# A change to a kernel

A Trainium2 kernel in Tile for eight cores. Each change is traced through the code before it is run; then its result is given, and at the end why.

## The inputs

From the reference program:

~~~python
kernel_name = 'mk_decoder_preln_d1_seqx_r4_526f86'
~~~

The reference program's inputs, by name, type and shape, before any split over the cores:

~~~text
x: bfloat16 [4, 512, 512]
ctx_2048: bfloat16 [4, 512, 512]
L0_attn_Wq: bfloat16 [512, 512]
L0_attn_Wk: bfloat16 [128, 512]
L0_attn_Wv: bfloat16 [128, 512]
L0_attn_Wo: bfloat16 [512, 512]
L0_ffn_w_gate: bfloat16 [2048, 512]
L0_ffn_w_up: bfloat16 [2048, 512]
L0_ffn_w_down: bfloat16 [512, 2048]
~~~

## The kernel

This version passes the check below.

~~~python
import numpy as np
from concourse import bass, mybir
from concourse.masks import make_identity
BF = mybir.dt.bfloat16
F32 = mybir.dt.float32
F16 = mybir.dt.float16
ACT = mybir.ActivationFunctionType
ALU = mybir.AluOpType
AX = mybir.AxisListType
MANUAL = {mybir.EngineType.SP}
GROUPS = [list(range(8))]
NEG = -1e30
MAGIC = 1536.0
EPS = 1e-5
def input_shard_spec():
    c8 = ("core_a", "core_b", "hbm")
    return {
        "x": (("core_a", "core_b"), None, None),
        "ctx_2048": (("core_a", "core_b"), None, None),
        "L0_ffn_w_gate": (c8, None),
        "L0_ffn_w_up": (c8, None),
        "L0_ffn_w_down": (None, c8),
    }
def kernel(tc, ins, outs):
    nc = tc.nc
    out = outs[0]
    V, S, G, T_ = nc.vector, nc.scalar, nc.gpsimd, nc.tensor
    from contextlib import ExitStack
    with ExitStack() as es:
        cp = es.enter_context(tc.sbuf_pool(name="const", bufs=1))
        wk = es.enter_context(tc.sbuf_pool(name="work", bufs=2))
        w1 = es.enter_context(tc.sbuf_pool(name="work1", bufs=1))
        pp = es.enter_context(tc.sbuf_pool(name="probs", bufs=5))
        ps_x = es.enter_context(tc.psum_pool(name="ps_x", bufs=3))
        ps_s = es.enter_context(tc.psum_pool(name="ps_s", bufs=2))
        ps_o = es.enter_context(tc.psum_pool(name="ps_o", bufs=1))
        xn = cp.tile([128, 4, 512], BF, name="xn")
        for t in range(4):
            (nc.sync if t % 2 == 0 else nc.scalar).dma_start(
                out=xn[:, t], in_=ins["x"][0, t * 128:(t + 1) * 128, :])
        wnat = {}
        for n, q in (("L0_attn_Wk", nc.scalar), ("L0_attn_Wq", nc.sync), ("L0_attn_Wv", nc.scalar)):
            o = ins[n].shape[0]
            wnat[n] = cp.tile([128, o // 128, 512], BF, name=n)
            q.dma_start(out=wnat[n][:], in_=ins[n][:, :].rearrange("(t p) i -> p t i", p=128))
        fw = cp.tile([128, 3, 1024], BF, name="fw")
        nc.scalar.dma_start(out=fw[:, 0].rearrange("p (t i) -> p t i", t=2),
                            in_=ins["L0_ffn_w_gate"][:, :].rearrange("(t p) i -> p t i", p=128))
        nc.sync.dma_start(out=fw[:, 1].rearrange("p (t i) -> p t i", t=2),
                          in_=ins["L0_ffn_w_up"][:, :].rearrange("(t p) i -> p t i", p=128))
        nc.scalar.dma_start(out=fw[:, 2].rearrange("p (t i) -> p t i", t=4),
                            in_=ins["L0_ffn_w_down"][:, :].rearrange("(t p) i -> p t i", p=128))
        wo = cp.tile([128, 4, 512], BF, name="wo")
        nc.sync.dma_start(out=wo[:], in_=ins["L0_attn_Wo"][:, :].rearrange("(t p) i -> p t i", p=128))
        pid = nc.partition_id()
        par = pid % 2
        xo = cp.tile([128, 2, 512], BF, name="xo")
        co = cp.tile([128, 2, 512], BF, name="co")
        for dst, src in ((xo, ins["x"]), (co, ins["ctx_2048"])):
            v = src[0, :, :].rearrange("(t s w p) f -> s w p t f", t=2, s=2, w=2)
            for s in range(2):
                nc.sync.dma_start(out=dst[64 * s:64 * s + 64, :, :], in_=v[s, bass.ds(par, 1)])
        coz = cp.tile([128, 2, 2, 512], BF, name="coz")
        vc = ins["ctx_2048"][0, :, :].rearrange("(t s w p) f -> s w p t f", t=2, s=2, w=2)
        for s in range(2):
            nc.sync.dma_start(out=coz[64 * s:64 * s + 64, :, s, :], in_=vc[s, bass.ds(par, 1)])
        ident = cp.tile([128, 128], BF, name="ident")
        make_identity(nc, ident[:])
        nhalf = cp.tile([128, 1], F32, name="nhalf")
        G.memset(nhalf[:], -0.5)
        warm = cp.tile([128, 1], F32, name="warm")
        S.activation(warm[:], nhalf[:], ACT.Exp)
        wkT = cp.tile([128, 4, 8, 32], BF, name="wkT")
        V.memset(wkT[:].rearrange("p k g d -> p (k g) d").bitcast(F32)[:, :, 8:16], 0.0)
        wqT = cp.tile([128, 4, 4, 8, 32], BF, name="wqT")
        V.memset(wqT[:].rearrange("p k j g d -> p (k j g) d").bitcast(F32)[:, :, 8:16], 0.0)
        def layernorm_stats(src, n, tag):
            st = wk.tile([128, n, 6], F32, name="st" + tag)
            mv = wk.tile([128, n, 2], F32, name="mv" + tag)
            rs = wk.tile([128, n], F32, name="rs" + tag)
            for t in range(n):
                V.bn_stats(st[:, t], src(t))
                V.bn_aggr(mv[:, t], st[:, t])
            V.tensor_scalar(rs[:], mv[:, :, 1], EPS, None, ALU.add)
            G.tensor_tensor(rs[:], rs[:], nhalf[:], ALU.pow)
            return mv, rs
        xl = xn
        xlT = cp.tile([128, 4, 512], BF, name="xlT")
        ident16 = cp.tile([128, 128], F16, name="ident16")
        V.tensor_copy(ident16[:], ident[:])
        ones = cp.tile([128, 128], F32, name="ones")
        V.memset(ones[:], 1.0)
        ones_b = cp.tile([128, 128], BF, name="ones_b")
        V.memset(ones_b[:], 1.0)
        qT = [cp.tile([128, 4, 4, 64], BF, name="qT%d" % s) for s in range(2)]
        kT = [cp.tile([128, 4, 512], BF, name="kT%d" % s) for s in range(2)]
        own = xlT[:].rearrange("p k (t w q) -> p k t w q", t=4, w=2)
        def qk(s):
            pm = ps_x.tile([128, 512], F32, name="x")
            for k in range(4):
                T_.matmul(pm[:], wkT[:, k, 4 * s:4 * s + 4, :], xlT[:, k, :], start=(k == 0), stop=False)
            T_.matmul(pm[:], e16[:].rearrange("p c d -> p (c d)"), onerow[:], start=False, stop=True)
            for c in range(4):
                if c % 2:
                    V.tensor_scalar(kT[s][:, c], pm[:], cm[:, c:c + 1], None, ALU.mult)
                else:
                    S.activation(kT[s][:, c], pm[:], ACT.Copy, scale=cm[:, c:c + 1])
            yield
            pm = ps_s.tile([128, 4, 4, 64], F32, name="s")
            for jj in range(4):
                for k in range(4):
                    T_.matmul(pm[:, jj], wqT[:, k, jj, 4 * s:4 * s + 4, :], own[:, k, :, bass.ds(par, 1), :],
                              start=(k == 0), stop=(k == 3))
                if jj % 2:
                    (V.tensor_copy if jj == 1 else S.copy)(
                        qT[s][:, :, jj - 1:jj + 1, :].rearrange("p t j q -> p j t q"), pm[:, jj - 1:jj + 1])
                yield
        woT = cp.tile([128, 4, 512], BF, name="woT")
        def v_and_rest():
            pm = ps_x.tile([128, 4, 128], F32, name="x")
            for t in range(4):
                for k in range(4):
                    T_.matmul(pm[:, t], xlT[:, k, t * 128:(t + 1) * 128], wvT[:, k], start=(k == 0), stop=(k == 3))
            S.copy(vp[:, :, :, 0:16], pm[:].rearrange("p t (g d) -> p t g d", d=16))
            yield
            for T in range(2):
                pt = ps_s.tile([128, 4, 128], BF, name="s")
                for nb in range(4):
                    T_.transpose(pt[:, nb], co[:, T, nb * 128:(nb + 1) * 128], ident[:])
                S.copy(vT[:, T, :, :, 0:64], pt[:].rearrange("p n (h c) -> p n h c", h=2))
                yield
            for k in range(4):
                pt = ps_s.tile([128, 4, 128], BF, name="s")
                for ob in range(4):
                    T_.transpose(pt[:, ob], wo[:, ob, k * 128:(k + 1) * 128], ident[:])
                S.copy(woT[:, k].rearrange("p (b o) -> p b o", b=4), pt[:])
                yield
        def max_pass(T, s, res):
            for t2 in range(2):
                t = 2 * T + t2
                W = (t + 1) * 128
                npk = 2 if t < 2 else 1
                for jp0 in range(0, 2, npk):
                    for c in range(4):
                        st = ps_x.tile([128, npk, W], F32, name="x")
                        for i in range(npk):
                            T_.matmul(st[:, i], qT[s][:, t, 2 * (jp0 + i):2 * (jp0 + i) + 2, :],
                                      kT[s][:, c, 0:W], start=True, stop=(T == 1))
                            if T == 0:
                                T_.matmul(st[:, i, W - 128:W], sel[:, 0:2, :], mk, start=False, stop=True)
                        if T == 0:
                            V.tensor_reduce(mxh[T][:, s, t2, jp0:jp0 + npk, c, 16], st[:], axis=AX.X,
                                            op=ALU.max, negate=True)
                        else:
                            jk = wk.tile([128, 512], BF, name="jk")
                            V.tensor_tensor_reduce(jk[:, 0:W], st[:, 0], mq[:, 512 - W:512], -1.0, 3e38,
                                                   ALU.add, ALU.min, mxh[T][:, s, t2, jp0, c, 16:17])
                        yield
            q2 = wk.tile([128, 2, 4, 64], BF, name="q2_%d" % s)
            pt = ps_x.tile([128, 4, 128], BF, name="x")
            for t2 in range(2):
                for jp in range(2):
                    T_.transpose(pt[:, t2 * 2 + jp], mxh[T][:, s, t2, jp].rearrange("p c d -> p (c d)"), ident[:])
            V.tensor_tensor(q2[:].rearrange("p t j q -> p (t j q)"), pt[:].rearrange("p a b -> p (a b)"),
                            qT[s][:, 2 * T:2 * T + 2].rearrange("p t j q -> p (t j q)"), ALU.add)
            res[s] = q2
            yield
        def exp_pass(T, s, res, on):
            q2 = res[s]
            ot = ps_o.tile([128, 4, 4, 17], F32, name="o")
            state = {"first": True}
            last = 2 * T + 1
            def pv(k, cs, pr):
                for i, c in enumerate(cs):
                    g = 4 * s + c
                    for j in range(4):
                        if k < last:
                            T_.matmul(ot[:, c, j, :], pr[:, i, j * 128:j * 128 + 128], vp[:, k, g, :],
                                      start=state["first"], stop=False, skip_group_check=True)
                        else:
                            T_.matmul(ot[64:128, c, j, :], pr[:, i, j * 64:j * 64 + 64], vp[:, k, g, :],
                                      start=False, stop=True, skip_group_check=True)
                        state["first"] = False
            pend = []
            for k in range(2 * T + 2):
                for c0 in range(0, 4, 2):
                    cs = (c0, c0 + 1)
                    ks = slice(k * 128, (k + 1) * 128)
                    st = ps_s.tile([128, 2, 512], F32, name="s")
                    pr = pp.tile([128, 2, 512], BF, name="p")
                    if k < last:
                        sv = st[:].rearrange("p i (j t q) -> p i j t q", j=4, t=2)
                        for i, c in enumerate(cs):
                            T_.matmul(sv[:, i], kT[s][:, c, ks], q2[:].rearrange("p t j q -> p j t q"),
                                      start=True, stop=(k < last - 1))
                        for i in range(2 if k == last - 1 else 0):
                            T_.matmul(sv[:, i, :, 0, :], mk, sel[:], start=False, stop=True)
                        S.activation(pr[:], st[:], ACT.Exp, scale=0.25)
                    else:
                        for i, c in enumerate(cs):
                            T_.matmul(st[:, i, 0:256], kT[s][:, c, ks], q2[:, 1], start=True, stop=False)
                        for i in range(2):
                            T_.matmul(st[:, i, 0:256], mk, sel[:], start=False, stop=True)
                        S.activation(pr[:, :, 0:256], st[:, :, 0:256], ACT.Exp, scale=0.25)
                    pend.append((k, cs, pr))
                    yield
                    if len(pend) > 1:
                        pv(*pend.pop(0))
                        yield
            while pend:
                pv(*pend.pop(0))
                yield
            ov = ot[:].rearrange("p c j d -> p (c j) d")
            rr = wk.tile([128, 16], F32, name="rr")
            V.reciprocal(rr[:], ov[:, :, 16])
            V.tensor_tensor(on[:, s * 256:(s + 1) * 256].rearrange("p (a d) -> p a d", d=16), ov[:, :, 0:16],
                            rr[:].unsqueeze(2).to_broadcast([128, 16, 16]), ALU.mult)
            yield
        x3 = cp.tile([128, 2, 512], F32, name="x3")
        def cross(T, on):
            pt = ps_x.tile([128, 4, 128], BF, name="x")
            for k in range(4):
                T_.transpose(pt[:, k], on[:, k * 128:(k + 1) * 128], ident[:])
            oT = wk.tile([128, 4, 128], BF, name="oT")
            S.copy(oT[:], pt[:])
            yield
            pm = ps_x.tile([128, 512], F32, name="x")
            for k in range(4):
                T_.matmul(pm[:], oT[:, k], woT[:, k], start=(k == 0), stop=(k == 3))
            x2 = wk.tile([128, 512], F32, name="x2")
            V.tensor_tensor(x2[:], pm[:], xo[:, T], ALU.add)
            mv, rs = layernorm_stats(lambda _: x2[:], 1, "b")
            qx = wk.tile([128, 512], BF, name="qx")
            V.tensor_scalar(qx[:], x2[:], mv[:, 0, 0:1], rs[:, 0:1], ALU.subtract, ALU.mult)
            yield
            nm = wk.tile([128, 2, 4], F32, name="nm")
            dg = w1.tile([128, 2, 4, 128], BF, name="dg")
            for mb in range(4):
                sts = [ps_x.tile([128, 512], F32, name="x") for _ in range(2)]
                for hh in range(2):
                    T_.matmul(sts[hh][:], qx[:, mb * 128:(mb + 1) * 128], coz[:, T, hh, :], start=True, stop=True)
                for hh in range(2):
                    V.tensor_reduce(nm[:, hh, mb:mb + 1], sts[hh][:], axis=AX.X, op=ALU.max, negate=True)
                    V.tensor_scalar(dg[:, hh, mb], ident[:], nm[:, hh, mb:mb + 1], None, ALU.mult)
                yield
            rn = wk.tile([128, 4, 2, 64], BF, name="rn")
            def normalise(hh, ot):
                rx = wk.tile([128, 4], F32, name="rx")
                V.reciprocal(rx[:], ot[:, :, 64])
                V.tensor_tensor(rn[:, :, hh], ot[:, :, 0:64], rx[:].unsqueeze(2).to_broadcast([128, 4, 64]), ALU.mult)
            def pv(ot, hh, nb, pr):
                for mb in range(4):
                    T_.matmul(ot[:, mb], pr[:, mb * 128:mb * 128 + 128], vT[:, T, nb, hh],
                              start=(nb == 0 and mb == 0), stop=(nb == 3), skip_group_check=True)
            if T == 0:
                ots = [ps_x.tile([128, 4, 65], F32, name="x") for _ in range(2)]
                prev = None
                for nb in range(5):
                    if nb < 4:
                        pr = pp.tile([128, 2, 512], BF, name="p")
                        st = ps_s.tile([128, 2, 512], F32, name="s")
                        for hh in range(2):
                            T_.matmul(st[:, hh], coz[:, T, hh, nb * 128:(nb + 1) * 128], qx[:], start=True, stop=False)
                        for hh in range(2):
                            T_.matmul(st[:, hh], ones_b[:], dg[:, hh], start=False, stop=True)
                        S.activation(pr[:], st[:], ACT.Exp, scale=0.125)
                        yield
                    if nb > 0:
                        for hh in range(2):
                            pv(ots[hh], hh, nb - 1, prev[:, hh])
                        yield
                    prev = pr
                for hh in range(2):
                    normalise(hh, ots[hh])
                yield
            else:
                pend = []
                for hh in range(2):
                    ot = ps_o.tile([128, 4, 65], F32, name="o")
                    for nb in range(4):
                        st = ps_x.tile([128, 512], F32, name="x")
                        T_.matmul(st[:], coz[:, T, hh, nb * 128:(nb + 1) * 128], qx[:], start=True, stop=False)
                        T_.matmul(st[:], ones_b[:], dg[:, hh], start=False, stop=True)
                        pr = pp.tile([128, 2, 512], BF, name="p")
                        S.activation(pr[:, 0], st[:], ACT.Exp, scale=0.125)
                        pend.append((ot, hh, nb, pr[:, 0]))
                        if len(pend) > 2:
                            pv(*pend.pop(0))
                        yield
                    while pend:
                        pv(*pend.pop(0))
                    normalise(hh, ot)
                yield
            pt = ps_x.tile([128, 4, 128], BF, name="x")
            for mb in range(4):
                T_.transpose(pt[:, mb], rn[:, mb].rearrange("p h c -> p (h c)"), ident[:])
            V.tensor_tensor(x3[:, T], x2[:], pt[:].rearrange("p a b -> p (a b)"), ALU.add)
            yield
        wq_all = cp.tile([128, 3, 8, 1024], BF, name="wq_all")
        fwT = cp.tile([128, 3, 1024], BF, name="fwT")
        asum = cp.tile([128, 4], F32, name="asum")
        G.memset(asum[:], 0.0)
        tot_all = cp.tile([128, 8, 4], F32, name="tot_all")
        wsc = cp.tile([128, 4], F32, name="wsc")
        mgc = cp.tile([128, 1], F32, name="mgc")
        G.memset(mgc[:], MAGIC)
        junk = w1.tile([128, 1024], BF, name="junk")
        def w_abs(m):
            S.activation(junk[:], fw[:, m], ACT.Abs, accum_out=asum[:, m:m + 1])
        def w_sum():
            pm = ps_x.tile([128, 4], F32, name="x")
            T_.matmul(pm[:], ones[:], asum[:], start=True, stop=True)
            tot = cp.tile([128, 4], F32, name="tot")
            V.tensor_copy(tot[:], pm[:])
            with tc.collective(replica_groups=GROUPS, shared_outs=[tot_all[:]], sems=1, stream="tot") as cc:
                (recv,) = cc.sems
                inc = cc.remote_dma_broadcast_einops(tot_all[:], tot[:], remote_sem=recv, repeat="R p f -> S p R f")
                cc.wait_inc(recv, inc, acquire=[tot_all[:]])
            yield
        rws = cp.tile([128, 4], F32, name="rws")
        def w_ternary():
            V.tensor_reduce(wsc[:], tot_all[:].rearrange("p r f -> p f r"), axis=AX.X, op=ALU.add)
            V.tensor_scalar(wsc[:], wsc[:], 1.0 / 1048576.0, EPS, ALU.mult, ALU.add)
            V.reciprocal(rws[:], wsc[:])
            yield
            for m in range(3):
                pt = ps_s.tile([128, 8, 128], BF, name="s")
                for i in range(8):
                    c0 = (i % 2) * 512 + i // 2 * 128 if m < 2 else (i % 4) * 256 + i // 4 * 128
                    T_.transpose(pt[:, i], fw[:, m, c0:c0 + 128], ident[:])
                t16 = w1.tile([128, 1024], F16, name="t16")
                S.activation(t16[:], pt[:].rearrange("p a b -> p (a b)"), ACT.Identity, scale=rws[:, m:m + 1],
                             bias=mgc[:])
                t1 = w1.tile([128, 1024], BF, name="t1")
                V.tensor_scalar(t1[:], t16[:], -MAGIC, 1.0, ALU.add, ALU.min)
                V.tensor_scalar(fwT[:, m], t1[:], -1.0, None, ALU.max)
                with tc.collective(replica_groups=GROUPS, shared_outs=[wq_all[:, m]], sems=1, stream="w%d" % m) as cc:
                    (recv,) = cc.sems
                    inc = cc.remote_dma_broadcast_einops(wq_all[:, m], fwT[:, m], remote_sem=recv,
                                                         repeat="R p f -> S p R f")
                    cc.wait_inc(recv, inc, acquire=[wq_all[:, m]])
                yield
        def ffn(T):
            mv, rs = layernorm_stats(lambda _: x3[:, T], 1, "c")
            xc = w1.tile([128, 512], F32, name="xc")
            V.tensor_scalar(xc[:], x3[:, T], mv[:, 0, 0:1], None, ALU.subtract)
            sc = wk.tile([128, 8], F32, name="sc")
            V.tensor_reduce(sc[:, 0:1], xc[:], axis=AX.X, op=ALU.max, apply_absolute_value=True)
            V.tensor_scalar(sc[:, 1:2], sc[:, 0:1], rs[:], 1.0 / 127.0, ALU.mult, ALU.mult)
            V.tensor_scalar(sc[:, 1:2], sc[:, 1:2], EPS, None, ALU.add)
            V.reciprocal(sc[:, 2:3], sc[:, 1:2])
            V.tensor_tensor(sc[:, 2:3], sc[:, 2:3], rs[:], ALU.mult)
            xq = wk.tile([128, 512], F16, name="xq")
            V.tensor_scalar(xq[:], xc[:], sc[:, 2:3], MAGIC, ALU.mult, ALU.add)
            V.tensor_scalar(sc[:, 3:4], sc[:, 1:2], wsc[:, 0:1], 0.5, ALU.mult, ALU.mult)
            V.scalar_tensor_tensor(sc[:, 4:5], sc[:, 1:2], wsc[:, 1:2], sc[:, 3:4], ALU.mult, ALU.mult)
            yield
            pt = ps_x.tile([128, 4, 128], F16, name="x")
            for k in range(4):
                T_.transpose(pt[:, k], xq[:, k * 128:(k + 1) * 128], ident16[:])
            xqT = wk.tile([128, 4, 128], BF, name="xqT")
            V.tensor_scalar(xqT[:], pt[:], -MAGIC, 127.0, ALU.add, ALU.min)
            yield
            h = wk.tile([128, 4, 512], BF, name="h")
            am = wk.tile([128, 4], F32, name="am")
            for oc in range(4):
                gu = []
                st2 = ps_s.tile([128, 2, 512], F32, name="s")
                for m in range(2):
                    st = st2[:, m]
                    w = wq_all[:, m].rearrange("p r (k o) -> p k r o", k=4)
                    for k in range(4):
                        T_.matmul(st, xqT[:, k], w[:, k, 2 * oc:2 * oc + 2, :], start=(k == 0), stop=(k == 3))
                    gu.append(st)
                th = w1.tile([128, 512], F32, name="th")
                S.activation(th[:], gu[0], ACT.Tanh, scale=sc[:, 3:4])
                a = wk.tile([128, 512], F32, name="a")
                V.scalar_tensor_tensor(a[:], th[:], 1.0, gu[0], ALU.add, ALU.mult)
                V.scalar_tensor_tensor(h[:, oc], a[:], sc[:, 4:5], gu[1], ALU.mult, ALU.mult)
                V.tensor_reduce(am[:, oc:oc + 1], h[:, oc], axis=AX.X, op=ALU.max, apply_absolute_value=True)
                yield
            V.tensor_reduce(sc[:, 5:6], am[:], axis=AX.X, op=ALU.max)
            V.tensor_scalar(sc[:, 6:7], sc[:, 5:6], 1.0 / 127.0, EPS, ALU.mult, ALU.add)
            V.reciprocal(sc[:, 7:8], sc[:, 6:7])
            dsc = wk.tile([128, 1], F32, name="dsc")
            V.tensor_scalar(dsc[:], sc[:, 6:7], wsc[:, 2:3], None, ALU.mult)
            hqT = wk.tile([128, 16, 128], BF, name="hqT")
            pms = [ps_o.tile([128, 256], F32, name="o"), ps_x.tile([128, 256], F32, name="x")]
            def down(hf, oc):
                for i in range(oc * 4, oc * 4 + 4):
                    w0 = (i % 2) * 512 + hf * 256
                    T_.matmul(pms[hf][:], hqT[:, i], wq_all[:, 2, i // 2, w0:w0 + 256], start=(i == 0), stop=(i == 15))
            for oc in range(5):
                if oc < 4:
                    hq = wk.tile([128, 512], F16, name="hq")
                    V.tensor_scalar(hq[:], h[:, oc], sc[:, 7:8], MAGIC, ALU.mult, ALU.add)
                    pt = ps_x.tile([128, 4, 128], F16, name="x")
                    for k in range(4):
                        T_.transpose(pt[:, k], hq[:, k * 128:(k + 1) * 128], ident16[:])
                    V.tensor_scalar(hqT[:, oc * 4:oc * 4 + 4], pt[:], -MAGIC, 127.0, ALU.add, ALU.min)
                if oc > 0:
                    down(0, oc - 1)
                yield
            y = wk.tile([128, 512], BF, name="y")
            ov = out[:, :, :].rearrange("b (t s w p) f -> t s p b w f", t=2, s=2, w=2)
            for hf in range(2):
                f = slice(hf * 256, hf * 256 + 256)
                for oc in range(4 if hf else 0):
                    down(1, oc)
                V.scalar_tensor_tensor(y[:, f], pms[hf][:], dsc[:], x3[:, T, f], ALU.mult, ALU.add)
                if T == 0:
                    ya = w1.tile([128, 8, 256], BF, name="ya%d" % hf)[:]
                else:
                    ya = (wo[:] if hf else fw[:, 0:2]).rearrange("p m (a f) -> p (m a) f", f=256)
                with tc.collective(replica_groups=GROUPS, shared_outs=[ya], sems=1, stream="y%d%d" % (T, hf)) as cc:
                    (recv,) = cc.sems
                    inc = cc.remote_dma_broadcast_einops(ya, y[:, f], remote_sem=recv, repeat="R p f -> S p R f")
                    cc.wait_inc(recv, inc, acquire=[ya])
                yv = ya.rearrange("p (b w) f -> p b w f", w=2)
                for s in range(2):
                    for w in range(2):
                        (nc.sync if s == 0 else nc.scalar).dma_start(out=ov[T, s][:, :, w, f],
                                                                     in_=yv[64 * s:64 * s + 64, :, w, :])
            yield
        def run(*streams):
            while True:
                for i, (g, n) in enumerate(streams):
                    for _ in range(n):
                        try:
                            next(g)
                        except StopIteration:
                            if i == 0:
                                return
                            break
        def step(g, n):
            for _ in range(n):
                next(g)
        def seq(*gens):
            for g in gens:
                yield from g
        on = [wk.tile([128, 512], BF, name="on") for _ in range(2)]
        q2a, q2b = {}, {}
        with tc.manual_schedule(engines={mybir.EngineType.PE, mybir.EngineType.Activation}):
            pt = ps_x.tile([128, 4, 128], BF, name="x")
            for k in range(4):
                T_.transpose(pt[:, k], wnat["L0_attn_Wk"][:, 0, k * 128:(k + 1) * 128], ident[:])
            S.copy(wkT[:, :, :, 0:16], pt[:].rearrange("p k (g d) -> p k g d", d=16))
            for t in range(4):
                mv, rs = layernorm_stats(lambda _: xn[:, t], 1, "a%d" % t)
                V.tensor_scalar(xl[:, t], xn[:, t], mv[:, 0, 0:1], rs[:], ALU.subtract, ALU.mult)
                pt = ps_s.tile([128, 4, 128], BF, name="s")
                for k in range(4):
                    T_.transpose(pt[:, k], xl[:, t, k * 128:(k + 1) * 128], ident[:])
                V.tensor_copy(xlT[:, :, t * 128:(t + 1) * 128], pt[:])
            cm = cp.tile([128, 4], F32, name="cm")
            G.memset(cm[:], 0.0)
            for c in range(4):
                G.memset(cm[32 * c:32 * c + 32, c:c + 1], 1.0)
            e16 = cp.tile([1, 4, 32], BF, name="e16")
            onerow = cp.tile([1, 512], BF, name="onerow")
            G.memset(e16[:], 0.0)
            G.memset(e16[:, :, 16:17], 1.0)
            G.memset(onerow[:], 1.0)
            mxh = [cp.tile([128, 2, 2, 2, 4, 32], BF, name="mxh%d" % T) for T in range(2)]
            for T in range(2):
                G.memset(mxh[T][:].rearrange("p a b c d e -> p (a b c d e)").bitcast(F32), 0.0)
            bq = cp.tile([128, 192], BF, name="bq")
            mq = cp.tile([128, 512], BF, name="mq")
            G.memset(bq[:].bitcast(F32), 0.0)
            for i in range(2):
                v = bq[64 * i:64 * i + 64]
                G.affine_select(out=v, in_=v, compare_op=ALU.is_ge, fill=NEG, base=64,
                                pattern=[[-1, 192]], channel_multiplier=1)
            G.memset(mq[:].bitcast(F32), 0.0)
            G.tensor_copy(mq[:, 384:512], bq[:, bass.ds(64 - par * 64, 128)])
            mk = mq[:, 384:512]
            sel = cp.tile([128, 4, 64], BF, name="sel")
            G.tensor_copy(sel[:], ident[:, 0:64].unsqueeze(1).to_broadcast([128, 4, 64]))
            vp = cp.tile([128, 4, 8, 17], BF, name="vp")
            G.memset(vp[:, :, :, 16:17], 1.0)
            vT = cp.tile([128, 2, 4, 2, 65], BF, name="vT")
            G.memset(vT[:, :, :, :, 64:65], 1.0)
            for hh in range(2):
                for T in range(2):
                    G.memset(coz[64 - 64 * hh:128 - 64 * hh, T, hh].bitcast(F32), 0.0)
            for k in range(4):
                pt = ps_x.tile([128, 4, 128], BF, name="x")
                for ob in range(4):
                    T_.transpose(pt[:, ob], wnat["L0_attn_Wq"][:, ob, k * 128:(k + 1) * 128], ident[:])
                S.copy(wqT[:, k, :, :, 0:16].rearrange("p j g d -> p g j d"),
                              pt[:].rearrange("p b (g j d) -> p (b g) j d", g=2, j=4))
            w_abs(0)
            q0 = qk(0)
            next(q0)
            w_abs(1)
            for _ in q0:
                pass
            w_abs(2)
            wvT = cp.tile([128, 4, 128], BF, name="wvT")
            pt = ps_x.tile([128, 4, 128], BF, name="x")
            for k in range(4):
                T_.transpose(pt[:, k], wnat["L0_attn_Wv"][:, 0, k * 128:(k + 1) * 128], ident[:])
            S.copy(wvT[:], pt[:])
        with tc.manual_schedule(engines=MANUAL):
            m00, m01, m10, m11 = [max_pass(T, s, q) for T, q in ((0, q2a), (1, q2b)) for s in range(2)]
            x0, x1 = cross(0, on[0]), cross(1, on[1])
            f0, f1 = ffn(0), ffn(1)
            pro = seq(qk(1), v_and_rest())
            run((m00, 2), (pro, 1), (w_sum(), 1))
            for _ in range(2):
                next(pro)
            wt = w_ternary()
            e00 = exp_pass(0, 0, q2a, on[0])
            run((e00, 1), (m01, 1), (pro, 1))
            run((m01, 1), (pro, 1))
            e01 = exp_pass(0, 1, q2a, on[0])
            run((e01, 1), (m10, 1), (pro, 1))
            run((pro, 1))
            run((m10, 1), (wt, 0))
            step(x0, 2)
            e10 = exp_pass(1, 0, q2b, on[1])
            e11 = exp_pass(1, 1, q2b, on[1])
            run((m11, 1), (e10, 1), (wt, 1))
            run((e10, 1))
            run((wt, 1))
            step(x0, 4)
            run((e11, 1))
            step(x1, 2)
            run((x0, 1))
            step(x1, 4)
            step(f0, 2)
            run((x1, 1))
            step(f1, 2)
            step(f0, 4)
            step(f1, 4)
            run((f0, 1))
            run((f1, 1))
~~~

## The check

Each version is built for the chip and then run in the instruction-level simulator with its race detector on. The run must end, and the outputs must be finite and agree with the reference within bounds. A version can fail by a data race, a semaphore race, a deadlock, NaN or inf, wrong values, a read of memory that it has not written, or a refusal by the build. The simulator fills memory that was never written with NaN and refuses most reads of bytes that still belong to an earlier tile. Tile gives a tile its slot at its first write; tiles of one tag take their slots in the order in which the code first writes them, while other ready work may be reordered; a deadlock over slots is found when the kernel is built. The race detector takes semaphore waits and drains, with what follows from them, as order. Queue order serves between TensorE's matmuls and transposes, except in the row-tile case below; on another engine it does not order a compute instruction's write after an earlier compute instruction's read, whatever the distance. It also counts as data races, when nothing orders them, two engines on one PSUM bank and 32-partition quadrant, reads included; two matmuls from different row tiles of one tiling mode into one bank and quadrant; and two Pool instructions in which different Q7 cores both read or both write the same 16 partitions, the cores being counted from each operand's start partition. A wait on an engine's compute instruction covers its earlier compute instructions. Most reads of SBUF or PSUM bytes last written under another tensor's name are refused, padding included.

## Change 1, to the kernel above

~~~diff
--- before.py
+++ after.py
@@ -225,13 +225,14 @@
             S.copy(oT[:], pt[:])
             yield
             pm = ps_x.tile([128, 512], F32, name="x")
-            for k in range(4):
-                T_.matmul(pm[:], oT[:, k], woT[:, k], start=(k == 0), stop=(k == 3))
+            T_.matmul(pm[:], ident[:], xo[:, T], start=True, stop=False)
+            for k in range(4):
+                T_.matmul(pm[:], oT[:, k], woT[:, k], start=False, stop=(k == 3))
+            mv, rs = layernorm_stats(lambda _: pm[:], 1, "b")
+            qx = wk.tile([128, 512], BF, name="qx")
+            V.tensor_scalar(qx[:], pm[:], mv[:, 0, 0:1], rs[:, 0:1], ALU.subtract, ALU.mult)
             x2 = wk.tile([128, 512], F32, name="x2")
-            V.tensor_tensor(x2[:], pm[:], xo[:, T], ALU.add)
-            mv, rs = layernorm_stats(lambda _: x2[:], 1, "b")
-            qx = wk.tile([128, 512], BF, name="qx")
-            V.tensor_scalar(qx[:], x2[:], mv[:, 0, 0:1], rs[:, 0:1], ALU.subtract, ALU.mult)
+            S.copy(x2[:], pm[:])
             yield
             nm = wk.tile([128, 2, 4], F32, name="nm")
             dg = w1.tile([128, 2, 4, 128], BF, name="dg")
@@ -302,8 +303,7 @@
         G.memset(asum[:], 0.0)
         tot_all = cp.tile([128, 8, 4], F32, name="tot_all")
         wsc = cp.tile([128, 4], F32, name="wsc")
-        mgc = cp.tile([128, 1], F32, name="mgc")
-        G.memset(mgc[:], MAGIC)
+        thr = cp.tile([128, 2, 4], F32, name="thr")
         junk = w1.tile([128, 1024], BF, name="junk")
         def w_abs(m):
             S.activation(junk[:], fw[:, m], ACT.Abs, accum_out=asum[:, m:m + 1])
@@ -317,23 +317,31 @@
                 inc = cc.remote_dma_broadcast_einops(tot_all[:], tot[:], remote_sem=recv, repeat="R p f -> S p R f")
                 cc.wait_inc(recv, inc, acquire=[tot_all[:]])
             yield
-        rws = cp.tile([128, 4], F32, name="rws")
+        def w_transpose():
+            for m in range(3):
+                if m < 2:
+                    pt = ps_s.tile([128, 4, 2, 128], BF, name="s")
+                    for k in range(4):
+                        for ob in range(2):
+                            T_.transpose(pt[:, k, ob], fw[:, m, ob * 512 + k * 128:ob * 512 + (k + 1) * 128], ident[:])
+                else:
+                    pt = ps_s.tile([128, 2, 4, 128], BF, name="s")
+                    for ii in range(2):
+                        for ob in range(4):
+                            T_.transpose(pt[:, ii, ob], fw[:, m, ob * 256 + ii * 128:ob * 256 + (ii + 1) * 128], ident[:])
+                S.copy(fwT[:, m], pt[:].rearrange("p a b c -> p (a b c)"))
+                yield
         def w_ternary():
             V.tensor_reduce(wsc[:], tot_all[:].rearrange("p r f -> p f r"), axis=AX.X, op=ALU.add)
             V.tensor_scalar(wsc[:], wsc[:], 1.0 / 1048576.0, EPS, ALU.mult, ALU.add)
-            V.reciprocal(rws[:], wsc[:])
-            yield
+            V.tensor_scalar(thr[:, 0], wsc[:], 0.5, None, ALU.mult)
+            V.tensor_scalar(thr[:, 1], wsc[:], -0.5, None, ALU.mult)
             for m in range(3):
-                pt = ps_s.tile([128, 8, 128], BF, name="s")
-                for i in range(8):
-                    c0 = (i % 2) * 512 + i // 2 * 128 if m < 2 else (i % 4) * 256 + i // 4 * 128
-                    T_.transpose(pt[:, i], fw[:, m, c0:c0 + 128], ident[:])
-                t16 = w1.tile([128, 1024], F16, name="t16")
-                S.activation(t16[:], pt[:].rearrange("p a b -> p (a b)"), ACT.Identity, scale=rws[:, m:m + 1],
-                             bias=mgc[:])
-                t1 = w1.tile([128, 1024], BF, name="t1")
-                V.tensor_scalar(t1[:], t16[:], -MAGIC, 1.0, ALU.add, ALU.min)
-                V.tensor_scalar(fwT[:, m], t1[:], -1.0, None, ALU.max)
+                neg = w1.tile([128, 1024], BF, name="neg")
+                pos = w1.tile([128, 1024], BF, name="pos")
+                V.tensor_scalar(neg[:], fwT[:, m], thr[:, 1, m:m + 1], None, ALU.is_lt)
+                V.tensor_scalar(pos[:], fwT[:, m], thr[:, 0, m:m + 1], None, ALU.is_gt)
+                V.tensor_tensor(fwT[:, m], pos[:], neg[:], ALU.subtract)
                 with tc.collective(replica_groups=GROUPS, shared_outs=[wq_all[:, m]], sems=1, stream="w%d" % m) as cc:
                     (recv,) = cc.sems
                     inc = cc.remote_dma_broadcast_einops(wq_all[:, m], fwT[:, m], remote_sem=recv,
@@ -505,30 +513,30 @@
             m00, m01, m10, m11 = [max_pass(T, s, q) for T, q in ((0, q2a), (1, q2b)) for s in range(2)]
             x0, x1 = cross(0, on[0]), cross(1, on[1])
             f0, f1 = ffn(0), ffn(1)
-            pro = seq(qk(1), v_and_rest())
+            pro = seq(qk(1), v_and_rest(), w_transpose())
             run((m00, 2), (pro, 1), (w_sum(), 1))
             for _ in range(2):
                 next(pro)
+            e00 = exp_pass(0, 0, q2a, on[0])
+            run((e00, 1), (m10, 1), (pro, 1))
+            run((m10, 2), (pro, 1))
+            run((pro, 1))
+            e10 = exp_pass(1, 0, q2b, on[1])
+            run((m01, 1), (e10, 1))
+            ee = seq(e10, exp_pass(0, 1, q2a, on[0]))
+            run((m11, 1), (ee, 1))
+            run((ee, 1))
+            next(x0)
+            next(x0)
             wt = w_ternary()
-            e00 = exp_pass(0, 0, q2a, on[0])
-            run((e00, 1), (m01, 1), (pro, 1))
-            run((m01, 1), (pro, 1))
-            e01 = exp_pass(0, 1, q2a, on[0])
-            run((e01, 1), (m10, 1), (pro, 1))
-            run((pro, 1))
-            run((m10, 1), (wt, 0))
-            step(x0, 2)
-            e10 = exp_pass(1, 0, q2b, on[1])
-            e11 = exp_pass(1, 1, q2b, on[1])
-            run((m11, 1), (e10, 1), (wt, 1))
-            run((e10, 1))
+            run((exp_pass(1, 1, q2b, on[1]), 3), (x0, 1), (wt, 1))
             run((wt, 1))
-            step(x0, 4)
-            run((e11, 1))
-            step(x1, 2)
+            next(x1)
+            next(x1)
             run((x0, 1))
+            step(f0, 1)
             step(x1, 4)
-            step(f0, 2)
+            step(f0, 1)
             run((x1, 1))
             step(f1, 2)
             step(f0, 4)
~~~

### Trace

1. Hunks in order.
- `cross`: `pm` (tag "x", one bank) gains a fifth matmul from `ident` and `xo[:, T]`. Statistics and `qx` now read `pm`, and `x2` becomes a ScalarE copy of `pm`.
- Constants: `mgc` and `rws` go; `thr` [128, 2, 4] F32 arrives.
- `w_transpose` is new: tag "s" PSUM tiles, writing `fwT[:, m]`.
- `w_ternary`: loses its PSUM tile, `t16`, `t1` and its first yield; gains `neg`, `pos` and an in-place rewrite of `fwT[:, m]`.
- Schedule: `pro` gains `w_transpose`; m10 moves before m01, e10 before e01; wt, x0, x1 and f0 interleave differently.

2. The accumulation in `cross`. `T_.matmul(pm[:], ident[:], xo[:, T], start=True, stop=False)` gives `ident.T @ xo`, which is `xo` with partitions 128 and 512 columns. That is 2 KiB of fp32, one bank. The four others use `start=False`, and only k=3 stops. The first clears the bits and overwrites; the rest add, as the Trainium skill's PSUM page states. Could another group open in that bank? The tile takes a whole bank and all five matmuls write the same columns, so no. Values 1·x are exact, so `pm` equals the old sum. `xo` is filled by two DMAs over partitions 0-63 and 64-127, and `ident` by `make_identity`.

3. New PSUM reads. `V.bn_stats(st[:, t], src(t))` has one fp32 PSUM input of 512 elements and an SBUF output. `V.tensor_scalar(qx[:], pm[:], mv..., rs...)` has one tensor input from PSUM and two fp32 pointers in SBUF. The only GpSimd instruction, the pow, touches `rs` and `nhalf` in SBUF. The lambda is evaluated inside the call, so it sees this `pm`. All are legal.

4. Question: do VectorE and ScalarE meet in `pm`'s bank? `S.copy(x2[:], pm[:])` and the VectorE reads share a bank and all quadrants, which would count as a race if unordered, reads included. Both access the same PSUM tile, and Tile's bank tracker serializes a same-bank pair of two engines within a tensor. The copy therefore waits for the `qx` instruction; the two are not concurrent. The suspicion ends there. The later readers of `x2` are `V.tensor_tensor(x3[:, T], x2[:], pt...)`, a tracked dependency. Tag "x2" has two slots for two uses.

5. `w_transpose` layout. Old index for m<2: c0=(i%2)*512+(i//2)*128. New slot (k, ob) is i=2k+ob with offset ob*512+k*128. For i=0, 3, 7 the old offsets are 0, 640, 896; the new (0,0), (1,1), (3,1) give 0, 640, 896. For m=2, i=4·ii+ob: old i=5 gives 256+128=384, new ob=1, ii=1 gives 384. The layout in `fwT` is unchanged. Each tile is 8×128 bf16 = 2 KiB, inside one bank of a 4 KiB slot of tag "s". Each transpose writes 128 consecutive bf16 elements starting on a 256-byte boundary, so the paired-word rule for narrow transposes holds. The ScalarE copy is bf16 to bf16, exact.

6. Ternary arithmetic. Old: round(w/wsc) clamped to ±1. New: `pos` is w > 0.5·wsc and `neg` is w < −0.5·wsc; `pos - neg` is in {−1, 0, 1}. A tie at exactly half rounds to even, 0, and the strict comparisons also give 0. Only values within a rounding error of the threshold can differ. `thr[:, 1, m:m+1]` and `thr[:, 0, m:m+1]` are [128, 1] fp32 pointers; both rows of `thr` are written from `wsc` first. `wsc` remains for `ffn`.

7. Who still uses removed names? `mgc` appeared only as the bias in the removed ACTIVATE, `rws` only as its scale. Nothing later names them. `neg` and `pos` are 2 KiB each, replacing `t16` and `t1` of 2 KiB each; there is no growth worth adding up.

8. In-place `fwT[:, m]`: ScalarE writes it, VectorE reads it twice, VectorE overwrites it, then the broadcast reads it. These are all accesses to one tile that Tile tracks. `neg` and `pos` have one slot each; m=1 waits for the m=0 subtract, which has no later dependency on m=1. No cycle.

9. Is `fwT` written before `wt` in program order? First run: m00 has 8+1=9 yields at two per round, so it ends in round 5. `pro` gets 4 steps, then 2 more: qk(1)'s five and the first of `v_and_rest`, so `vp` is written. `pro` then has 2+4+3=9 steps left. e00 yields 4 exps, 3 + 1 pv and 1 final = 9, so the first loop gives `pro` 9 steps, covering all of `w_transpose`. `run((pro, 1))` would finish any remainder. `wt` comes later.

10. Are the `q2` dictionaries filled in time? e00 needs `q2a[0]`, from m00, complete. e10 starts after `run((m10, 2), ...)` has exhausted m10 (17 yields), so `q2b[0]` exists. The e01 in `ee` begins only after e10; m01 is already exhausted, so `q2a[1]` exists. e11 follows m11. Tags "q2_0" and "q2_1" hold two slots for two tiles each.

11. Slots of `ps_o`, one buffer. Order: e00, e10, e01, e11, x1's two `ot`, then f0, f1. `seq(e10, ...)` starts e01's tile only after e10's final multiply is emitted. e11 starts after `run((ee, 1))`. Each predecessor's readers are emitted before the next first write, so there is no circular wait.

12. Slots of `ps_x`, three. x0 holds two `ots` late. e11 yields 8+7+1+1=17; at 3 per round it ends in round 6, so x0 gets 5 steps: four `mb` and the nb=0 exp. `ots` are not yet written. x1's two steps use `pt` then `pm`, both completing. `run((x0, 1))` then writes `ots`, normalises, and takes one `pt`. Nothing else holds a slot. `pm` of x0 lives until the ScalarE copy, which waits for the matmuls into `pm` and for the VectorE reads of it.

13. Other single buffers. `dg`: x0's last use is emitted by `run((x0, 1))`, before `step(x1, 4)`. `xc`: f0's uses finish in its first step, f1 comes later. `on[0]` gets halves from e00 and e01 before `next(x0)`; `on[1]` from e10 and e11 before `next(x1)`.

14. f0 takes 1+1 steps around x1's four. Its first step reads `x3[:, 0]`, written by x0's last step; its second writes `xqT` before `step(f0, 4)`. `wq_all` was filled beside e11, before `run((wt, 1))`. Collectives still go tot, w0, w1, w2, then y, identical on all cores. `fw[:, 0:2]` as `ya` is last read by `w_transpose`, far earlier.

15. Weighing: no fault found. The riskiest new access is ScalarE's read of `pm` beside the VectorE reads of the same bank, closed by Tile's serialization of `S.copy(x2[:], pm[:])` against `V.tensor_scalar(qx[:], pm[:], ...)`. What is left is an unseen slot cycle or builder rule. The forecast is a pass.

Verdict before the run: it passes the check (chance of passing: 88 in 100).

### Result

The version passed the check.

## Why change 1 passed

A near version read memory that it had not written, or went out of bounds:

~~~text
concourse.bass_interp.WorkerFailure: Worker process crashed during simulation: 1 (exit code 1), 3 (exit code 1), 4 (exit code 1), 5 (exit code 1), 6 (exit code 1), 7 (exit code 1), 8 (exit code 1)
Worker 1 raised RuntimeError: Attempt to read data for sbuf tensor x3_173 (id: 29) accessed memory that's uninitialized
(The other workers' errors are in this exception's `raised`, and on stderr.)
~~~

From that version to this one (the hunks that bear on the fault; 3 others are left out):

~~~diff
--- before.py
+++ after.py
@@ -506,25 +514,25 @@
             x0, x1 = cross(0, on[0]), cross(1, on[1])
             f0, f1 = ffn(0), ffn(1)
-            pro = seq(qk(1), v_and_rest())
+            pro = seq(qk(1), v_and_rest(), w_transpose())
             run((m00, 2), (pro, 1), (w_sum(), 1))
             for _ in range(2):
                 next(pro)
+            e00 = exp_pass(0, 0, q2a, on[0])
+            run((e00, 1), (m10, 1), (pro, 1))
+            run((m10, 2), (pro, 1))
+            run((pro, 1))
+            e10 = exp_pass(1, 0, q2b, on[1])
+            run((m01, 1), (e10, 1))
+            ee = seq(e10, exp_pass(0, 1, q2a, on[0]))
+            run((m11, 1), (ee, 1))
+            run((ee, 1))
+            next(x0)
+            next(x0)
             wt = w_ternary()
-            e00 = exp_pass(0, 0, q2a, on[0])
-            run((e00, 1), (m01, 1), (pro, 1))
-            run((m01, 1), (pro, 1))
-            e01 = exp_pass(0, 1, q2a, on[0])
-            run((e01, 1), (m10, 1), (pro, 1))
-            run((pro, 1))
-            run((m10, 1), (wt, 1))
-            step(x0, 2)
-            e10 = exp_pass(1, 0, q2b, on[1])
-            e11 = exp_pass(1, 1, q2b, on[1])
-            run((m11, 1), (e10, 1), (wt, 1))
-            run((e10, 1))
+            run((exp_pass(1, 1, q2b, on[1]), 3), (x0, 1), (wt, 1))
             run((wt, 1))
-            step(x0, 4)
-            run((e11, 3), (x0, 1))
-            step(x1, 2)
+            next(x1)
+            next(x1)
+            run((x0, 1))
             step(f0, 1)
             step(x1, 4)
~~~

The easiest place to break is the hand-written order of the generators. The first step of `ffn(0)` reads `x3[:, 0]`, and the only writer is the last line of `cross(0, on[0])`, `V.tensor_tensor(x3[:, T], x2[:], ...)`, reached on the generator's sixteenth step: 2 for `oT` and `qx`, 4 for `mb`, 8 for `nb`, 1 for `normalise`, 1 for this add. Tile orders accesses as the code issues them, so a read issued before its write has no write to wait for.

Here x0 takes 2 steps, then 5 beside `exp_pass(1, 1, ...)` (17 yields, three a round), and `run((x0, 1))` drains the remaining 9 before `step(f0, 1)`.

The near version went from `run((e11, 3), (x0, 1))` through `step(x1, 2)` to `step(f0, 1)`. By count x0 stood at 2 + 4 + 5 = 11 of 16, so `x3[:, 0]` was unwritten. The message names `x3_173` as uninitialized. The added `run((x0, 1))` is what prevents that. The message does not print the reading instruction; the first `ffn(0)` read is the likely one. The rule that the simulator refuses reads of unwritten bytes comes from the check.

On a chip. No chip run of this version is shown, and a pass in the simulator leaves that open.

The trace in hindsight. The forecast was right. Step 14 decided the real risk: `x3[:, 0]` is "written by x0's last step" before f0's first step, with step 12 counting x0's five steps beside e11 and the drain by `run((x0, 1))`. Step 15 ranked the `pm` bank as riskiest instead; the near run shows the x3 order to be the tested one. Step 2 is false in "so `pm` equals the old sum": `xo` now enters the fp32 accumulation first instead of last, so the sums agree only up to rounding. The pass settles the slot order at the build, and in the simulator the PSUM sharing by `bn_stats`, `qx` and `S.copy` and the rounding differences.

To carry over. When hand-stepped generators are reordered, count each one's yields up to the line that writes a shared tile, and check that the producer has passed that line before the consumer's first step that reads it.
